# A change to a kernel

A Trainium2 kernel in Tile. Each change is traced through the code before it is run; then its result is given, and at the end why.

## The inputs

From the reference program:

~~~python
kernel_name = 'mk_adj_ffn_d2_adj_256_772a80'
~~~

The reference program's inputs, by name, type and shape:

~~~text
x: float32 [3327, 256]
adj: int32 [3327, 3327]
L0_gnn_W1: float32 [256, 256]
L0_gnn_b1: float32 [256]
L0_gnn_W2: float32 [256, 256]
L0_gnn_b2: float32 [256]
L0_gnn_W3: float32 [256, 256]
L0_gnn_b3: float32 [256]
L0_gnn_a: float32 [2, 256]
L0_ffn_gate_w: float32 [256, 16]
L0_ffn_gate_b: float32 [16]
L0_ffn_w1: float32 [16, 256, 512]
L0_ffn_w2: float32 [16, 256, 512]
L0_ffn_w3: float32 [16, 512, 256]
L1_gnn_W: float32 [256, 256]
L1_gnn_a: float32 [512, 1]
L1_ffn_ln_w: float32 [256]
L1_ffn_ln_b: float32 [256]
L1_ffn_W: float32 [256, 256]
L1_ffn_b: float32 [256]
~~~

## The kernel

This version passes the check below. Parts that the changes do not touch are left out, as marked.

~~~python
from collections import deque
from contextlib import ExitStack
from functools import partial
from itertools import cycle
import concourse.bass as bass
import concourse.tile as tile
from concourse import mybir
from concourse.masks import make_identity
from concourse._compat import with_exitstack
F32 = mybir.dt.float32
I32 = mybir.dt.int32
BF16 = mybir.dt.bfloat16
FP8 = mybir.dt.float8e4
AF = mybir.ActivationFunctionType
ALU = mybir.AluOpType
AX = mybir.AxisListType
PSUM = bass.MemoryType.PSUM
P = 128
ALPHA = 0.2
EPS = 1e-5
N_STEPS = 30
S = 100.0
G = 4
MOST = 6
@with_exitstack
def gat_moe_gat_recurrent_ffn(ctx: ExitStack, tc: tile.TileContext, a: dict, out: bass.AP):
    nc = tc.nc
    N, D = a["x"].shape
    KD = D // P
    NT = (N + P - 1) // P
    NP = NT * P
    PAIRS = NT // 2
    REST = N - 2 * P * (PAIRS - 1)
    assert NT % 2 == 0 and N == NP - 1
    E = a["gate_w"].shape[1]
    HID = a["w1"].shape[2]
    FH = HID // P
    assert D == 2 * P and KD == 2
    groups = [range(t, min(t + G, NT)) for t in range(0, NT, G)]
    groups0 = [range(0, 4), range(4, 10), range(10, 16), range(16, 22), range(22, 26)]
    groups1 = [range(max(t - 2, 0), t + 2) for t in range(0, NT, G)]
    groups2 = [range(t, min(t + 3, NT)) for t in range(0, NT, 3)]
    assert groups0[-1][-1] == NT - 1
    def rows(t):
        return P if t < NT - 2 else (REST + 1 - t % 2) // 2
    def spread(n):
        cut = n - n % 16
        return [r for r in ((0, cut), (cut, n)) if r[0] < r[1]]
    def every_partition(ap, n):
        return bass.AP(tensor=ap.tensor, offset=ap.offset, ap=[[0, P], [1, n]])
    const = ctx.enter_context(tc.tile_pool(name="const", bufs=1))
    small = ctx.enter_context(tc.tile_pool(name="small", bufs=4))
    state = ctx.enter_context(tc.tile_pool(name="state", bufs=1))
    x = state.tile([P, NT, D], F32, name="x")
    nc.vector.memset(x[:, NT - 1, :], 0.0)
    if REST < P:
        nc.vector.memset(x[:, NT - 2, :], 0.0)
    def move_pairs(dram, tile, c0, c1, into_dram):
        def move(dst, src):
            nc.sync.dma_start(*((dst, src) if into_dram else (src, dst)))
        full = min(c1, PAIRS - 1)
        if full > c0:
            move(
                dram[c0 * 2 * P : full * 2 * P, :].rearrange("(t p b) d -> p t (b d)", p=P, b=2),
                tile[:, : 2 * (full - c0), :].rearrange("p (t b) d -> p t (b d)", b=2),
            )
        if c1 == PAIRS:
            base, last = (PAIRS - 1) * 2 * P, 2 * (PAIRS - 1 - c0)
            for r0, r1 in spread(REST // 2):
                move(
                    dram[base + 2 * r0 : base + 2 * r1, :].rearrange("(p b) d -> p (b d)", b=2),
                    tile[r0:r1, last : last + 2, :].rearrange("p b d -> p (b d)"),
                )
            if REST % 2:
                move(dram[base + REST - 1 : base + REST, :], tile[REST // 2 : REST // 2 + 1, last, :])
    for ts in groups:
        move_pairs(a["x"], x[:, ts[0] : ts[-1] + 1, :], ts[0] // 2, (ts[-1] + 1) // 2, False)
    ident = const.tile([P, P], F32, name="ident")
    make_identity(nc, ident)
    neg_half = const.tile([P, MOST], F32, name="neg_half")
    nc.vector.memset(neg_half, -0.5)
    real = const.tile([P, 1], F32, name="real")
    nc.gpsimd.iota(
        real, pattern=[[0, 1]], base=rows(NT - 1), channel_multiplier=-1, allow_small_or_imprecise_dtypes=True
    )
    nc.vector.tensor_scalar(real, real, 0.0, None, op0=ALU.is_gt)
    def inverse(src, scale=1.0):
        n = len(src)
        mv = small.tile([P, MOST, 2], F32, name="mv")
        for j in range(n):
            st = small.tile([P, 6], F32, name="st")
            nc.vector.bn_stats(st, src[j])
            nc.vector.bn_aggr(mv[:, j, :], st)
        ve = small.tile([P, MOST], F32, name="ve")
        nc.vector.tensor_scalar(ve[:, :n], mv[:, :n, 1], EPS, 1.0 / scale**2, op0=ALU.add, op1=ALU.mult)
        r = small.tile([P, MOST], F32, name="rstd")
        power = nc.gpsimd.tensor_tensor(r[:, :n], ve[:, :n], neg_half[:, :n], ALU.pow)
        return r, mv, power.ins
    def normalized(src, dst, scale=1.0):
        r, mv, power = inverse(src, scale)
        for j in range(len(src)):
            nc.vector.tensor_scalar(
                dst[j], src[j], mv[:, j, 0:1], r[:, j : j + 1], op0=ALU.subtract, op1=ALU.mult
            )
        return power
    def without_mean(wv, n_out, ones, p):
        for k in range(KD):
            nc.tensor.matmul(p[:, :n_out], lhsT=ones, rhs=wv[:, k, :], start=(k == 0), stop=(k == KD - 1))
        for k in range(KD):
            nc.vector.scalar_tensor_tensor(
                wv[:, k, :], p[:, :n_out], -1.0 / D, wv[:, k, :], op0=ALU.mult, op1=ALU.add
            )
    def turned(two, work, ps):
        pt = ps.tile([P, 2, KD, P], F32, name="bank")
        hT = work.tile([P, 2, KD, P], F32, name="hT")
        for j in range(2):
            for k in range(KD):
                nc.tensor.transpose(pt[:, j, k, :], two[:, j, k * P : (k + 1) * P], ident)
        nc.scalar.copy(hT, pt)
        return hT
    def project(groups, wv, n_out, finish, work, ps, ps_p, aside, raw=True):
        pending = None
        def products(hT, t, r):
            for j in range(2):
                p = ps_p()
                for k in range(KD):
                    nc.tensor.matmul(
                        p[:, :n_out], lhsT=hT[:, j, k, :], rhs=wv[:, k, :], start=(k == 0), stop=(k == KD - 1)
                    )
                finish(t + j, p, *([r[:, j : j + 1]] if raw else []))
        for ts in groups:
            n = len(ts)
            tiles = [x[:, t, :] for t in ts]
            if raw:
                r, _, power = inverse(tiles)
            else:
                xn = work.tile([P, G, D], F32, name="xn")
                power = normalized(tiles, [xn[:, j, :] for j in range(n)])
            aside(ts, power)
            for j0 in range(0, n, 2):
                hT = turned(x[:, ts[j0] : ts[j0] + 2, :] if raw else xn[:, j0 : j0 + 2, :], work, ps)
                if pending:
                    products(*pending)
                pending = hT, ts[j0], r[:, j0 : j0 + 2] if raw else None
        products(*pending)
    class Scores:
        def __init__(self, pool, heads, s=None):
            self.s = pool.tile([P, NT, 2, heads], F32, name="s") if s is None else s
            self.row = pool.tile([P, NT, heads], F32, name="row")
            self.full = pool.tile([P, NT, heads], F32, name="full")
            self.part = pool.tile([P, NT, heads], F32, name="part")
            self.minus = pool.tile([P, NT, heads], F32, name="minus")
        def finish(self, t0, t1):
            nc.scalar.activation(self.full[:, t0:t1], self.s[:, t0:t1, 1], AF.Exp)
            nc.scalar.activation(self.part[:, t0:t1], self.s[:, t0:t1, 1], AF.Exp, scale=ALPHA)
            nc.scalar.activation(self.row[:, t0:t1], self.s[:, t0:t1, 0], AF.Exp, scale=1.0 - ALPHA)
            nc.vector.tensor_scalar(self.minus[:, t0:t1], self.part[:, t0:t1], -1.0, None, op0=ALU.mult)
    quick = []
    def attend(sc, wh, heads, row_groups, per_bank, finish, finished, pools, later, spread, leave=False):
        work, rows_p, ps_r, ps_o = pools
        W = wh.shape[3]
        most = max(len(ts) for ts in row_groups)
        parts = [(ts, h) for ts in row_groups for h in range(heads)]
        queue, by_dma, room = spread
        factors = dram.tile([NT * heads, P], F32, name=f"factors{heads}")
        def put_factors():
            p = ps_r.tile([P, 512], F32, name="bank")[: NT * heads, :P]
            nc.tensor.transpose(p, sc.row.rearrange("p t h -> p (t h)"), ident)
            lines = room()[: NT * heads, :P]
            nc.vector.tensor_copy(lines, p)
            queue.dma_start(factors, lines)
        def row_factors(ts, h):
            rb = rows_p.tile([P, most * P], F32, name="rb")
            if parts.index((ts, h)) >= by_dma:
                here = factors[ts[0] * heads + h : ts[0] * heads + h + 1, :]
                queue.dma_start(
                    rb[:, : len(ts) * P].rearrange("p (c q) -> p c q", q=P),
                    bass.AP(tensor=here.tensor, offset=here.offset, ap=[[0, P], [heads * P, len(ts)], [1, P]]),
                )
                return rb
            for c0 in range(0, len(ts), 4):
                some = ts[c0 : c0 + 4]
                p = ps_r.tile([P, 4, P], F32, name="bank")
                for c, t in enumerate(some):
                    nc.tensor.matmul(
                        p[:, c, :], lhsT=sc.row[:, t, h : h + 1].to_broadcast([P, P]), rhs=ident,
                        start=True, stop=True,
                    )
                nc.scalar.copy(
                    rb[:, c0 * P : (c0 + len(some)) * P], p[:, : len(some), :].rearrange("p c q -> p (c q)")
                )
            return rb
        def close(ts, h, po):
            for c, t in enumerate(ts):
                pr = rows(t)
                r = small.tile([P, 1], F32, name="r")
                nc.vector.reciprocal(r[:pr], po[c][:pr, W - 1 : W])
                finish(t, pr, h, po[c][:pr, : W - 1], r[:pr])
                yield
            if h == heads - 1:
                yield from finished(ts)
        closing = iter(())
        following = row_factors(*parts[0])
        for k, (ts, h) in enumerate(parts):
            n = len(ts)
            rb = following
            acc = [ps_o.tile([P, 512], F32, name=f"acc{q}") for q in range((n + per_bank - 1) // per_bank)]
            po = [acc[c // per_bank][:, (c % per_bank) * W : (c % per_bank + 1) * W] for c in range(n)]
            for j in range(NT):
                if j == 2 and k == 0:
                    put_factors()
                if j == (4 if k + 1 >= by_dma else NT // 2) and k + 1 < len(parts):
                    following = row_factors(*parts[k + 1])
                e = work.tile([P, most * P], F32, name="e")
                nc.scalar.activation(
# ... lines 216 to 218 left out
                pT = work.tile([P, most * P], F32, name="pT")
                masked = nc.vector.scalar_tensor_tensor(
                    pT[:, : n * P], e[:, : n * P], sc.part[:, j, h : h + 1],
                    adjT[:, j // 2, ts[0] * P : (ts[-1] + 1) * P, j % 2], op0=ALU.add, op1=ALU.mult,
                )
                for c in range(n):
                    nc.tensor.matmul(
                        po[c], lhsT=pT[:, c * P : (c + 1) * P], rhs=wh[:, j, h, :],
                        start=(j == 0 and c % per_bank == 0), stop=(j == NT - 1),
                        skip_group_check=True,
                    )
                if j >= 2 and (next(closing, later) is later and later and later[0] in quick or later and j % 2 == 0):
                    later.popleft()(masked.ins)
            for _ in closing:
                pass
            while later and later[0] in quick:
                later.popleft()(None)
            closing = close(ts, h, po)
        if leave:
            return closing
        for _ in closing:
            pass
        while later:
            later.popleft()(None)
    graph = ctx.enter_context(tc.tile_pool(name="graph", bufs=1))
    adj_pairs = graph.tile([P, PAIRS, NP], BF16, name="adjT")
    adjT = adj_pairs.bitcast(FP8).rearrange("p c (i b) -> p c i b", b=2)
    def take_graph(ts, behind):
        b = in_bytes
        first, n = ts[0] * P, len(ts) * P
        pieces = [(0, n, N + 1)]
        if first + n == NP:
            pieces = [(0, n - 2, N + 1), (n - 2, n - 1, N)]
            nc.sync.dma_start(b[n - 2 : n, :], no_row.bitcast(FP8))
        for r0, r1, w in pieces:
            with tc.issue_after(behind):
                behind = nc.gpsimd.dma_start(
                    b[r0:r1, :w],
                    bass.AP(
                        tensor=a["adj"].tensor, offset=a["adj"].offset + (first + r0) * N, ap=[[N, r1 - r0], [1, w]]
                    ),
                ).ins
        pairs = b.bitcast(BF16)[:n].rearrange("(c p i) n -> c i p n", p=P, i=2)
        for c in range(len(ts) // 2):
            for i in range(2):
                t = ts[0] + 2 * c + i
                nc.sync.dma_start(adj_pairs[:, :, t * P : (t + 1) * P], pairs[c, i], transpose=True)
        return behind
    CAP = NT * P
    SLOTS = (2 * N - E) // P + E
    ALWAYS = (2 * N + E * P // 2) // P + 2
    dram = ctx.enter_context(tc.tile_pool(name="dram", bufs=1, space=bass.MemoryType.DRAM))
    lists = dram.tile([E * CAP, 2], F32, name="lists")
    table_x = dram.tile([NP, D], F32, name="table_x")
    given = dram.tile([2 * NP + SLOTS * P, D], F32, name="given")
    in_bytes = dram.tile([MOST * P, NP], FP8, name="in_bytes")
    no_row = dram.tile([2, NP // 4], F32, name="no_row")
    rec = ctx.enter_context(tc.tile_pool(name="rec", bufs=1))
    lw = rec.tile([P, KD], F32, name="lw")
    lb = rec.tile([P, KD], F32, name="lb")
    fb = rec.tile([P, D], F32, name="fb")
    ones_r = rec.tile([P, P], F32, name="ones_r")
    def layer1_parameters():
        for dst, src in (
            (wv1[:, :, 2:], a["gW"].rearrange("(k p) c -> p k c", p=P)),
            (va.rearrange("p s d -> p (s d)"), every_partition(a["ga"], 2 * D)),
            (fW, a["fWT"].rearrange("(k p) d -> p k d", p=P)),
            (lw, a["ln_w"]),
            (lb, a["ln_b"]),
            (fb, every_partition(a["fb"], D)),
        ):
            tc.keep_in_program_order(nc.scalar.dma_start(dst, src))
        nc.vector.memset(ones_r, 1.0)
    def score_vectors():
        for k in range(KD):
            for s in range(2):
                tc.keep_in_program_order(
                    nc.vector.scalar_tensor_tensor(
                        prod, wv1[:, k, 2:], 1.0, va[:, s, :], op0=ALU.mult, op1=ALU.mult,
                        accum_out=wv1[:, k, s : s + 1],
                    )
                )
    with ExitStack() as moe:
        route_p = moe.enter_context(tc.tile_pool(name="route", bufs=1))
        ones = route_p.tile([P, P], F32, name="ones")
        nc.vector.memset(ones, 1.0)
        before = route_p.tile([P, P], F32, name="before")
        part = route_p.tile([P, 1], F32, name="part")
        rank = route_p.tile([P, 1, E], F32, name="rank")
        region = route_p.tile([P, 1, E], F32, name="region")
        pair = route_p.tile([P, NT, 2, 2], F32, name="pair")
        seen = route_p.tile([P, NT + 1, E], F32, name="seen")
        nc.vector.memset(seen[:, 0, :], 0.0)
        gw = route_p.tile([P, KD, E], F32, name="gate_w")
        gb = route_p.tile([P, 1, E], F32, name="gate_b")
        H = 2
        C = D // H
        keep = moe.enter_context(tc.tile_pool(name="keep0", bufs=1))
        wh = keep.tile([P, NT, H, C + 1], F32, name="wh")
        sc = Scores(keep, H)
        ps = moe.enter_context(tc.tile_pool(name="ps0", bufs=4, space=PSUM))
        ps_o = moe.enter_context(tc.tile_pool(name="ps0o", bufs=2, space=PSUM))
        nc.vector.memset(wh[:, :, :, C : C + 1], 1.0)
        def bank():
            return ps.tile([P, 512], F32, name="bank")
        with ExitStack() as pre:
            work = pre.enter_context(tc.tile_pool(name="work0", bufs=2))
            hold = pre.enter_context(tc.tile_pool(name="hold0", bufs=1))
            zero = hold.tile([P, E * CAP * 2 // P], F32, name="zero")
# ... lines 328 to 332 left out
            def once(name, shape, src):
                t = hold.tile(shape, F32, name=name)
                nc.gpsimd.dma_start(t, src)
                return t
            w1 = once("gw1", [P, H, D], a["W1"].rearrange("(h c) d -> c h d", c=P))
            w2 = once("gw2", [P, H, D], a["W2"].rearrange("(h c) d -> c h d", c=P))
# ... lines 339 to 342 left out
            wv = hold.tile([P, KD, D + 2 * H], F32, name="wv")
# ... lines 344 to 353 left out
            shift = hold.tile([P, 2, H], F32, name="shift")
# ... lines 355 to 363 left out
            def split0(t, p):
                nc.vector.tensor_tensor(
                    wh[:, t, :, :C], p[:, :D].rearrange("p (h c) -> p h c", h=H),
                    b3.rearrange("p (h c) -> p h c", h=H), ALU.add,
                )
                nc.vector.tensor_tensor(
                    sc.s[:, t], p[:, D : D + 2 * H].rearrange("p (s h) -> p s h", h=H), shift, ALU.add
                )
                if t % G == G - 1 or t == NT - 1:
                    sc.finish(t - t % G, t + 1)
            behind = None
            def first_rows(ts, power):
                nonlocal behind
                behind = power
                if ts is groups[3]:
                    take_graph(groups0[0], behind)
# ... lines 380 to 384 left out
            nc.gpsimd.dma_start(gb[:, 0, :], every_partition(a["gate_b"], E))
            def numbers(dst, pattern, base, step):
                nc.gpsimd.iota(
                    dst, pattern=pattern, base=base, channel_multiplier=step, allow_small_or_imprecise_dtypes=True
                )
# ... lines 390 to 396 left out
            )
        def add_scaled(t, pr, h, po, r):
            xs = x[:pr, t, h * C : (h + 1) * C]
            nc.vector.scalar_tensor_tensor(xs, po, r, xs, op0=ALU.mult, op1=ALU.add)
        run = moe.enter_context(tc.tile_pool(name="edge0", bufs=3))
        rows_p = moe.enter_context(tc.tile_pool(name="rows0", bufs=2))
        gate = moe.enter_context(tc.tile_pool(name="gate", bufs=1))
        turn = moe.enter_context(tc.tile_pool(name="turn", bufs=2))
        def route(ts):
# ... lines 406 to 422 left out
            def wide(col):
                return col[:, :n, None].to_broadcast(whole)
            def gtile(name):
                return gate.tile([P, MOST, E], F32, name=name)[:, :n, :]
            def gcol(name):
                return gate.tile([P, MOST], F32, name=name)
            logit, one, two, tmp = gtile("logit"), gtile("one"), gtile("two"), gtile("tmp")
            nc.vector.tensor_tensor(logit, pg, gb.to_broadcast(whole), ALU.add)
            def best(hot, m, r):
                nc.vector.tensor_reduce(m[:, :n], logit, AX.X, ALU.max)
                nc.vector.tensor_tensor(hot, logit, wide(m), ALU.is_equal)
                nc.vector.tensor_tensor(hot, hot, rank.to_broadcast(whole), ALU.mult)
                nc.vector.tensor_reduce(r[:, :n], hot, AX.X, ALU.max)
                nc.vector.tensor_tensor(hot, hot, wide(r), ALU.is_equal)
# ... lines 437 to 457 left out
            at = gate.tile([P, 2, MOST], F32, name="at")
            ati = gate.tile([P, 2, MOST], I32, name="ati")
# ... lines 460 to 473 left out
            def list_tokens(j, t, s, behind):
# ... lines 475 to 480 left out
                if behind:
                    tc.add_manual_dep(
# ... lines 483 to 496 left out
                def piece(behind):
                    if next(pieces, pieces) is not pieces:
                        later.appendleft(piece)
                quick.append(piece)
                later.append(piece)
        FIRST = 16
        EARLY = groups0[2][-1] + 1
        assert EARLY < NT - 1 and (2 * P * EARLY - E * (P - 1)) / P >= FIRST
        SETS = 3
        BLOCKS = 4
        BLOCK = E * NT // BLOCKS
        assert BLOCK * BLOCKS == E * NT and BLOCK <= P
        hold = moe.enter_context(tc.tile_pool(name="hold1", bufs=1))
        table = hold.tile([1, 2, SLOTS], I32, name="table")
        used = hold.tile([1, 1], I32, name="used")
        which = hold.tile([P, SLOTS], I32, name="which")
        to = hold.tile([P, SLOTS], I32, name="to")
        weight = hold.tile([P, SLOTS], F32, name="weight")
        taken = hold.tile([E, 1], F32, name="taken")
        first_set = hold.tile([P, 3 * KD * HID], F32, name="first_set")
        row = gate.tile([P, MOST, D], F32, name="row")
        listed = row.rearrange("p j d -> p (j d)")[:BLOCK, : BLOCKS * P * 2]
        listed = listed.rearrange("c (b p k) -> c b p k", b=BLOCKS, k=2)
        begin = hold.tile([P, BLOCKS], F32, name="begin")
        numbers(begin, [[BLOCK * P, BLOCKS]], 0, P)
        two = rec.tile([P, 2, SLOTS], F32, name="prod")
        numbers(two[:, 0, :], [[1, SLOTS]], 0, 0)
        numbers(two[:, 1, :], [[P, SLOTS]], 2 * NP, 1)
        cnt = hold.tile([E, 6], F32, name="cnt")
        cnti = hold.tile([E, 1], I32, name="cnti")
        vec = hold.tile([E, 3], F32, name="vec")
        nc.vector.tensor_copy(vec[:, 0:1], part[:E])
        room_m = rec.tile([P, 2, SLOTS], F32, name="bb")
        room_r = rec.tile([P, 3, SLOTS], F32, name="fW")
        room_p = rec.tile([P, BLOCKS, SLOTS], F32, name="va")
        room_t = rec.tile([P, 2, SLOTS], F32, name="wc")
        def find_tiles(end, s0, n):
            here = slice(s0, s0 + n)
            nc.sync.dma_start(
                listed.rearrange("c b p k -> c b (p k)"), lists.rearrange("(b c p) k -> c b (p k)", c=BLOCK, p=P)
            )
            pc = bank()
            nc.tensor.matmul(pc[:E, 0:1], lhsT=seen[:, end, :], rhs=ones[:, 0:1], start=True, stop=True)
            nc.vector.tensor_copy(cnt[:, 0:1], pc[:E, 0:1])
            nc.vector.tensor_scalar(cnt[:, 1:2], pc[:E, 0:1], float(P - 1 if s0 else 0), None, op0=ALU.add)
            nc.vector.tensor_copy(cnti, cnt[:, 1:2])
            nc.vector.tensor_scalar(cnti, cnti, 7, None, op0=ALU.arith_shift_right)
# ... lines 544 to 546 left out
            yield
            nc.tensor.matmul(pc[:E, 1:2], lhsT=before[:E, :E], rhs=cnt[:, 2:3], start=True, stop=True)
            if s0:
                nc.tensor.matmul(pc[0:1, 2:3], lhsT=cnt[:, 2:3], rhs=ones[:E, 0:1], start=True, stop=True)
                nc.vector.tensor_copy(used, pc[0:1, 2:3])
            nc.vector.tensor_copy(cnt[:, 3:4], pc[:E, 1:2])
# ... lines 553 to 558 left out
            yield
            tile_no = two[:, 0, :n]
            mine = room_m[:E, :, :n]
            nc.vector.tensor_scalar(mine[:, 0, :], tile_no[:E], cnt[:, 4:5], None, op0=ALU.is_ge)
# ... lines 563 to 565 left out
            if s0:
                nc.vector.tensor_tensor(cnt[:, 3:4], cnt[:, 3:4], taken, ALU.subtract)
            nc.vector.tensor_scalar(vec[:, 1:2], part[:E], float(CAP), None, op0=ALU.mult)
            nc.vector.scalar_tensor_tensor(
                vec[:, 1:2], cnt[:, 3:4], -float(P), vec[:, 1:2], op0=ALU.mult, op1=ALU.add
# ... lines 571 to 574 left out
            yield
            pq = bank()[:, : 3 * n].rearrange("p (q s) -> p q s", q=3)
            for q in range(3):
                nc.tensor.matmul(
                    pq[:, q, :], lhsT=vec[:, q : q + 1].to_broadcast([E, P]), rhs=mine[:, 1, :], start=True, stop=True
                )
            nc.vector.tensor_copy(table[:, 0, here], pq[0:1, 0, :])
# ... lines 582 to 594 left out
            valid = rowf[:, 2, :]
            nc.vector.tensor_scalar(valid, rowf[:, 1, :], part[:, 0:1], None, op0=ALU.is_gt)
            yield
            pick = room_p[:BLOCK, :, :n]
            for b in range(BLOCKS):
                nc.vector.tensor_scalar(
                    pick[:, b, :], rowf[:BLOCK, 0, :], begin[:BLOCK, b : b + 1], None, op0=ALU.is_equal
                )
            yield
            pw = bank()[:, : 2 * n].rearrange("p (k s) -> p k s", k=2)
            for k in range(2):
                for b in range(BLOCKS):
                    nc.tensor.matmul(
                        pw[:, k, :], lhsT=listed[:, b, :, k], rhs=pick[:, b, :], start=(b == 0), stop=(b == BLOCKS - 1)
                    )
            second, tof, spare = room_t[:, 0, :n], room_t[:, 1, :n], two[:, 1, here]
            nc.vector.tensor_scalar(second, pw[:, 0, :], float(NP), -float(NP), op0=ALU.is_ge, op1=ALU.mult)
            nc.vector.tensor_tensor(which[:, here], second, pw[:, 0, :], ALU.add)
            nc.vector.tensor_copy(weight[:, here], pw[:, 1, :])
            nc.vector.tensor_tensor(tof, pw[:, 0, :], spare, ALU.subtract)
            nc.vector.tensor_tensor(tof, tof, valid, ALU.mult)
            nc.vector.tensor_tensor(to[:, here], tof, spare, ALU.add)
        places = []
        def gathered(s):
            if s % 3 == 0 or s == ALWAYS:
                places.append(rows_p.tile([P, MOST * P], F32, name="rb"))
            row = places[-1][:, (s % 3) * D : (s % 3 + 1) * D]
            nc.gpsimd.indirect_dma_start(
                out=row, out_offset=None, in_=table_x[: EARLY * P, :] if s < FIRST else table_x,
                in_offset=bass.IndirectOffsetOnAxis(ap=which[:, s : s + 1], axis=0),
            )
            return row
        behind = None
        sets = [first_set]
        def matrices(s):
            if s == 1:
                sets.append(keep.tile([P, NT * H * (C + 1)], F32, name="wh"))
            size = 3 * KD * HID
            if s % SETS == 0:
                m = first_set
            else:
                m = sets[1][:, (s % SETS - 1) * size : (s % SETS) * size]
            third = size // 3
            return (
                m[:, :third].rearrange("p (k h) -> p k h", k=KD),
                m[:, third : 2 * third].rearrange("p (k h) -> p k h", k=KD),
# ... lines 641 to 643 left out
        def weights(s):
            nonlocal behind
            with tc.issue_after(behind) if behind else ExitStack():
                e, new = nc.values_load_multi_w_load_instructions(
                    table[0:1, 0:2, s], engines=[mybir.EngineType.SP], min_val=0, max_val=E - 1,
                    skip_runtime_bounds_check_because="numbers of experts, and 0 or 1",
                )[1]
            kw = {} if s < SETS or s in fresh else {"cond": new}
            if s < SETS:
                ew[s] = matrices(s)
            w1, w2, w3 = ew[s % SETS]
            nc.sync.dma_start(w1, a["w1"][bass.ds(e, 1)].rearrange("e (k p) h -> p (e k) h", p=P), **kw)
            nc.sync.dma_start(w2, a["w2"][bass.ds(e, 1)].rearrange("e (k p) h -> p (e k) h", p=P), **kw)
            behind = nc.sync.dma_start(w3, a["w3"][bass.ds(e, 1)].rearrange("e (f p) o -> p (e f) o", p=P), **kw).ins
        def recurrence_parameters(bank):
            pb = bank()[:, :D]
            for k in range(KD):
                nc.tensor.matmul(
                    pb, lhsT=lb[:, k : k + 1].to_broadcast([P, P]), rhs=fW[:, k, :], start=(k == 0), stop=(k == KD - 1)
                )
            nc.vector.tensor_tensor(bb, pb, fb, ALU.add)
            nc.vector.tensor_scalar(bb, bb, S, None, op0=ALU.mult)
            pc = bank()[:, :D]
            for k in range(KD):
                nc.vector.tensor_scalar(wc[:, k, :], fW[:, k, :], lw[:, k : k + 1], None, op0=ALU.mult)
                nc.tensor.matmul(pc, lhsT=ones_r, rhs=wc[:, k, :], start=(k == 0), stop=(k == KD - 1))
            for k in range(KD):
                nc.vector.scalar_tensor_tensor(wc[:, k, :], pc, -1.0 / D, wc[:, k, :], op0=ALU.mult, op1=ALU.add)
                nc.vector.tensor_scalar(wc[:, k, :], wc[:, k, :], S, None, op0=ALU.mult)
        def features_first(row):
            pt = ps_o.tile([P, 512], F32, name="acc0")[:, :D].rearrange("p (k q) -> p k q", k=KD)
            hT = turn.tile([P, 2, KD, P], F32, name="hT")[:, 0]
            for k in range(KD):
                nc.tensor.transpose(pt[:, k, :], row[:, k * P : (k + 1) * P], ident)
            nc.scalar.copy(hT, pt)
            return hT
        def product(hT, w):
            p = bank().rearrange("p (f q) -> p f q", f=FH)
            for f in range(FH):
                for k in range(KD):
                    nc.tensor.matmul(
                        p[:, f, :], lhsT=w[:, k, f * P : (f + 1) * P], rhs=hT[:, k, :],
                        start=(k == 0), stop=(k == KD - 1),
                    )
            return p
        def edge(name):
            return run.tile([P, MOST * P], F32, name=name)[:, :HID].rearrange("p (f q) -> p f q", f=FH)
        ahead = deque()
        def results(s, hidT):
            w3 = ew[s % SETS][2]
            po = ps_o.tile([P, 512], F32, name="acc1")[:, :D]
            for f in range(FH):
                nc.tensor.matmul(po, lhsT=hidT[:, f, :], rhs=w3[:, f, :], start=(f == 0), stop=(f == FH - 1))
            y0 = 6 * KD * HID + s % 2 * D
            y = sets[1][:, y0 : y0 + D]
            nc.vector.tensor_scalar(y, po, weight[:, s : s + 1], None, op0=ALU.mult)
            put = nc.gpsimd.indirect_dma_start(
                out=given, out_offset=bass.IndirectOffsetOnAxis(ap=to[:, s : s + 1], axis=0), in_=y, in_offset=None
            )
            tc.declare_no_dep(put.ins, group="given", reason="no two results have the same row")
            tc.add_to_no_dep_group("given", put.ins)
        def work_off(s0, s1, aside):
            hT = features_first(ahead.popleft())
            made = None
            for s in range(s0, s1 + 1):
# ... lines 709 to 717 left out
                if s < s1:
# ... lines 719 to 722 left out
                    nc.scalar.activation(act, pa, AF.Silu)
                    next(aside, None)
                    pb = product(hT, ew[s % SETS][1])
                    made = edge("pT")
# ... lines 727 to 731 left out
                if s + SETS - 1 < s1:
                    weights(s + SETS - 1)
                next(aside, None)
        def begin_tiles():
            yield from find_tiles(EARLY, 0, FIRST)
            yield
            weights(0)
        later = deque()
        closing = attend(
            sc, wh, H, groups0, 3, add_scaled, route, (run, rows_p, ps, ps_o), later,
            (nc.sync, 4, lambda: first_set), True,
        )
        ahead.append(gathered(3))
        weights(1)
        def aside():
            for _ in closing:
                if later:
                    later.popleft()(None)
                yield
            while later:
                for _ in range(min(2, len(later))):
                    later.popleft()(None)
                yield
            yield from find_tiles(NT, FIRST, SLOTS - FIRST)
        prod = rec.tile([P, D], F32, name="prod")
        fW = rec.tile([P, KD, D], F32, name="fW")
        wc = rec.tile([P, KD, D], F32, name="wc")
        bb = rec.tile([P, D], F32, name="bb")
        wv1 = rec.tile([P, KD, D + 2], F32, name="wv1")
        va = rec.tile([P, 2, D], F32, name="va")
# ... lines 762 to 772 left out
    kept = dram.tile([NP, D], F32, name="kept")
    steps = ctx.enter_context(tc.tile_pool(name="steps", bufs=2))
    ps = ctx.enter_context(tc.tile_pool(name="ps2", bufs=2, space=PSUM))
    with ExitStack() as st:
        keep = st.enter_context(tc.tile_pool(name="keep2", bufs=1))
        s_wh = keep.tile([P, NT, 1, D + 3], F32, name="s_wh")
        wh = s_wh[:, :, :, 2:]
        sc = Scores(keep, 1, s_wh[:, :, 0, 0:2].rearrange("p t (s h) -> p t s h", h=1))
        work = st.enter_context(tc.tile_pool(name="work2", bufs=2))
        ps_o = st.enter_context(tc.tile_pool(name="ps2o", bufs=2, space=PSUM))
        names = cycle(("th", "z", "zT"))
        def add_results(some):
            for ts in some:
                n, two = len(ts), []
                for k in range(2):
                    here = slice(k * NP + ts[0] * P, k * NP + (ts[-1] + 1) * P)
                    two.append(steps.tile([P, G, D], F32, name=next(names))[:, :n, :])
                    nc.sync.dma_start(two[k], given[here, :].rearrange("(t p) d -> p t d", p=P))
                here = x[:, ts[0] : ts[-1] + 1, :]
                for k in range(2):
                    nc.vector.tensor_tensor(here, here, two[k], ALU.add)
        without_mean(wv1, D + 2, ones_r, ps.tile([P, 512], F32, name="bank"))
        recurrence_parameters(lambda: ps.tile([P, 512], F32, name="bank"))
        add_results(groups1[:3])
        tc.keep_in_program_order(nc.vector.memset(wh[:, :, :, D : D + 1], 1.0))
        count = 1
        def spot():
            nonlocal count
            count += 1
            return ps_o.tile([P, 512], F32, name=f"acc{count % 3}")
        def split1(t, p, r):
            nc.scalar.activation(s_wh[:, t, 0, : D + 2], p[:, : D + 2], AF.Copy, scale=r)
            for ts in groups1:
                if t == ts[-1]:
                    sc.finish(ts[0], t + 1)
        project(
            groups1, wv1, D + 2, split1, work, ps, spot,
            lambda ts, power: add_results(groups1[groups1.index(ts) + 3 :][:1]),
        )
        nc.vector.tensor_scalar(wh[:, NT - 1], wh[:, NT - 1], real[:, 0:1], None, op0=ALU.mult)
        run = st.enter_context(tc.tile_pool(name="edge2", bufs=3))
        rows_p = st.enter_context(tc.tile_pool(name="rows2", bufs=2))
        fin = st.enter_context(tc.tile_pool(name="fin2", bufs=2))
        def add_elu(t, pr, h, po, r):
            low = fin.tile([P, D], F32, name="low")
            high = fin.tile([P, D], F32, name="high")
            nc.vector.tensor_scalar(low[:pr], po, r, 0.0, op0=ALU.mult, op1=ALU.min)
            nc.vector.tensor_scalar(high[:pr], po, r, 0.0, op0=ALU.mult, op1=ALU.max)
            nc.scalar.activation(low[:pr], low[:pr], AF.Exp)
            nc.vector.scalar_tensor_tensor(high[:pr], low[:pr], -1.0, high[:pr], op0=ALU.add, op1=ALU.add)
            nc.vector.tensor_tensor(x[:pr, t, :], x[:pr, t, :], high[:pr], ALU.add)
        def begin_state(ts):
            here = slice(ts[0] * P, (ts[-1] + 1) * P)
            nc.sync.dma_start(kept[here, :].rearrange("(t p) d -> p t d", p=P), x[:, ts[0] : ts[-1] + 1, :])
            yield
            tiles = [x[:, t, :] for t in ts]
            normalized(tiles, tiles, S)
        attend(
            sc, wh, 1, groups2, 1, add_elu, begin_state, (run, rows_p, ps, ps_o), deque(),
            (nc.sync, 1, lambda: fin.tile([P, D], F32, name="low")),
        )
    with ExitStack() as st:
        ps_t = st.enter_context(tc.tile_pool(name="ps3t", bufs=2, space=PSUM))
        turns = cycle((ps, ps_t))
        ps_o = st.enter_context(tc.tile_pool(name="ps3o", bufs=2, space=PSUM))
        last_p = st.enter_context(tc.tile_pool(name="last", bufs=2))
        def inv_norm(stats, n):
            v = small.tile([P, G, 2], F32, name="v")
            for j in range(n):
                nc.vector.bn_aggr(v[:, j, :], stats[:, j, :])
            r = small.tile([P, G], F32, name="rr")
            nc.gpsimd.tensor_scalar(r[:, :n], v[:, :n, 1], EPS, None, op0=ALU.add)
            nc.gpsimd.tensor_tensor(r[:, :n], r[:, :n], neg_half[:, :n], ALU.pow)
            return r
        def turn_group(ts):
            n = len(ts)
            hs = x[:, ts[0] : ts[0] + n, :]
            th = steps.tile([P, G, D], F32, name="th")
            z = steps.tile([P, G, D], F32, name="z")
            nc.scalar.activation(th[:, :n, :], hs, AF.Tanh, scale=1.0 / S)
            nc.gpsimd.tensor_tensor(th[:, :n, :], th[:, :n, :], hs, ALU.add)
            nc.scalar.activation(z[:, :n, :], th[:, :n, :], AF.Silu, scale=1.0 / S)
            stats = small.tile([P, G, 6], F32, name="stats")
            pool = next(turns)
            pt = [pool.tile([P, 2, KD, P], F32, name="bank") for _ in range(0, n, 2)]
            for j in range(n):
                nc.vector.bn_stats(stats[:, j, :], z[:, j, :])
                for k in range(KD):
                    tc.keep_in_program_order(
                        nc.tensor.transpose(pt[j // 2][:, j % 2, k, :], z[:, j, k * P : (k + 1) * P], ident)
                    )
            return pt, stats
        def next_state(step, ts, pt, stats):
            n = len(ts)
            hs = x[:, ts[0] : ts[0] + n, :]
            rr = inv_norm(stats, n)
            zT = steps.tile([P, G, KD, P], F32, name="zT")
            for c in range(n // 2):
                nc.scalar.copy(zT[:, 2 * c : 2 * c + 2, :, :], pt[c])
            po = ps_o.tile([P, G, D], F32, name="po")
            for j in range(n):
                for k in range(KD):
                    tc.keep_in_program_order(
                        nc.tensor.matmul(
                            po[:, j, :], lhsT=zT[:, j, k, :], rhs=wc[:, k, :],
                            start=(k == 0), stop=(k == KD - 1),
                        )
                    )
            for j in range(n):
                nc.vector.scalar_tensor_tensor(
                    x[:, ts[0] + j, :], po[:, j, :], rr[:, j : j + 1], bb, op0=ALU.mult, op1=ALU.add
                )
            if step == N_STEPS - 1:
                here = slice(ts[0] * P, (ts[-1] + 1) * P)
                old = last_p.tile([P, G, D], F32, name="old")
                nc.sync.dma_start(old[:, :n, :], kept[here, :].rearrange("(t p) d -> p t d", p=P))
                nc.vector.scalar_tensor_tensor(hs, hs, 1.0 / S, old[:, :n, :], op0=ALU.mult, op1=ALU.add)
                move_pairs(out, hs, ts[0] // 2, (ts[-1] + 1) // 2, True)
        parts = [(step, ts) for step in range(N_STEPS) for ts in groups]
        for i in range(0, len(parts), 2):
            two = [part + turn_group(part[1]) for part in parts[i : i + 2]]
            for part in two:
                next_state(*part)
_OUT = ((3327, 256), "float32")
def kernel(**inputs):
    import numpy as _np
    import concourse.bacc as _bacc
    import concourse.tile as _tile
    from concourse import mybir as _mybir
    from concourse.bass_utils import run_bass_kernel_spmd as _run
    def halves(v):
        return v.reshape(2, 128).T
    laid_out = {
        "x": inputs["x"],
        "adj": inputs["adj"],
        "W1": inputs["L0_gnn_W1"],
        "b1": halves(inputs["L0_gnn_b1"]),
        "W2": inputs["L0_gnn_W2"],
        "b2": halves(inputs["L0_gnn_b2"]),
        "W3T": inputs["L0_gnn_W3"].T,
        "b3": inputs["L0_gnn_b3"],
        "aT": inputs["L0_gnn_a"].T,
        "gate_w": inputs["L0_ffn_gate_w"],
        "gate_b": inputs["L0_ffn_gate_b"],
        "w1": inputs["L0_ffn_w1"],
        "w2": inputs["L0_ffn_w2"],
        "w3": inputs["L0_ffn_w3"],
        "gW": inputs["L1_gnn_W"],
        "ga": inputs["L1_gnn_a"].reshape(-1),
        "ln_w": halves(inputs["L1_ffn_ln_w"]),
        "ln_b": halves(inputs["L1_ffn_ln_b"]),
        "fWT": inputs["L1_ffn_W"].T,
        "fb": inputs["L1_ffn_b"],
    }
    nc = _bacc.Bacc("TRN2", target_bir_lowering=False, num_devices=1)
    arrays, args = {}, {}
    for name, v in laid_out.items():
        v = _np.ascontiguousarray(v)
        arrays[f"in_{name}_dram"] = v
        args[name] = nc.dram_tensor(f"in_{name}_dram", v.shape, _mybir.dt.from_np(v.dtype), kind="ExternalInput").ap()
    out = nc.dram_tensor("out_0_dram", _OUT[0], _mybir.dt.from_np(_np.dtype(_OUT[1])), kind="ExternalOutput").ap()
    with _tile.TileContext(nc) as tc:
        gat_moe_gat_recurrent_ffn(tc, args, out)
    r = _run(nc, [arrays], core_ids=[0])
    return r.results[0]["out_0_dram"]
~~~

## The check

Each version is built for the chip and then run in the instruction-level simulator with its race detector on. The run must end, and the outputs must be finite and agree with the reference within bounds. A version can fail by a data race, a semaphore race, a deadlock, NaN or inf, wrong values, a read of memory that it has not written, or a refusal by the build. The simulator fills memory that was never written with NaN and refuses most reads of bytes that still belong to an earlier tile. Tile gives a tile its slot at its first write; tiles of one tag take their slots in the order in which the code first writes them, while other ready work may be reordered; a deadlock over slots is found when the kernel is built. The race detector takes semaphore waits and drains, with what follows from them, as order. Queue order serves between TensorE's matmuls and transposes, except in the row-tile case below; on another engine it does not order a compute instruction's write after an earlier compute instruction's read, whatever the distance. It also counts as data races, when nothing orders them, two engines on one PSUM bank and 32-partition quadrant, reads included; two matmuls from different row tiles of one tiling mode into one bank and quadrant; and two Pool instructions in which different Q7 cores both read or both write the same 16 partitions, the cores being counted from each operand's start partition. A wait on an engine's compute instruction covers its earlier compute instructions. Most reads of SBUF or PSUM bytes last written under another tensor's name are refused, padding included.

## Change 1, to the kernel above

~~~diff
--- before.py
+++ after.py
@@ -9,6 +9,7 @@
 from concourse._compat import with_exitstack
 F32 = mybir.dt.float32
 I32 = mybir.dt.int32
+I16 = mybir.dt.int16
 BF16 = mybir.dt.bfloat16
 FP8 = mybir.dt.float8e4
 AF = mybir.ActivationFunctionType
@@ -844,7 +845,9 @@
             nc.gpsimd.tensor_scalar(r[:, :n], v[:, :n, 1], EPS, None, op0=ALU.add)
             nc.gpsimd.tensor_tensor(r[:, :n], r[:, :n], neg_half[:, :n], ALU.pow)
             return r
-        def turn_group(ts):
+        apart = [dram.tile([G * P, 2, D], BF16, name=f"apart{q}") for q in range(2)]
+        spare_p = st.enter_context(tc.tile_pool(name="spare", bufs=2))
+        def activated(ts):
             n = len(ts)
             hs = x[:, ts[0] : ts[0] + n, :]
             th = steps.tile([P, G, D], F32, name="th")
@@ -853,28 +856,48 @@
             nc.gpsimd.tensor_tensor(th[:, :n, :], th[:, :n, :], hs, ALU.add)
             nc.scalar.activation(z[:, :n, :], th[:, :n, :], AF.Silu, scale=1.0 / S)
             stats = small.tile([P, G, 6], F32, name="stats")
-            pool = next(turns)
-            pt = [pool.tile([P, 2, KD, P], F32, name="bank") for _ in range(0, n, 2)]
             for j in range(n):
                 nc.vector.bn_stats(stats[:, j, :], z[:, j, :])
-                for k in range(KD):
-                    tc.keep_in_program_order(
-                        nc.tensor.transpose(pt[j // 2][:, j % 2, k, :], z[:, j, k * P : (k + 1) * P], ident)
-                    )
-            return pt, stats
-        def next_state(step, ts, pt, stats):
+            return z, stats
+        def turn_here(ts):
+            n = len(ts)
+            z, stats = activated(ts)
+            pool = next(turns)
+            zT = steps.tile([P, G, KD, P], F32, name="zT")
+            for c in range(n // 2):
+                pt = pool.tile([P, 2, KD, P], F32, name="bank")
+                for j in range(2):
+                    for k in range(KD):
+                        tc.keep_in_program_order(
+                            nc.tensor.transpose(pt[:, j, k, :], z[:, 2 * c + j, k * P : (k + 1) * P], ident)
+                        )
+                nc.scalar.copy(zT[:, 2 * c : 2 * c + 2, :, :], pt)
+            return lambda j, k: zT[:, j, k, :], stats
+        def turn_away(ts, q):
+            n = len(ts)
+            z, stats = activated(ts)
+            parts = spare_p.tile([P, G, 2, D], I16, name="parts")
+            nc.scalar.copy(parts[:, :n], z[:, :n].bitcast(I16).rearrange("p j (d b) -> p j b d", b=2))
+            nc.sync.dma_start(
+                apart[q][: n * P].rearrange("(j p) b d -> p j (b d)", p=P),
+                parts[:, :n].bitcast(BF16).rearrange("p j b d -> p j (b d)"),
+            )
+            zT = spare_p.tile([P, KD, G * P], F32, name="zTa")
+            nc.sync.dma_start(
+                zT.bitcast(BF16)[:, :, : n * 2 * P],
+                apart[q][: n * P].rearrange("t b d -> (t b) d"), transpose=True,
+            )
+            return lambda j, k: zT[:, k, j * P : (j + 1) * P], stats
+        def next_state(step, ts, zT, stats):
             n = len(ts)
             hs = x[:, ts[0] : ts[0] + n, :]
             rr = inv_norm(stats, n)
-            zT = steps.tile([P, G, KD, P], F32, name="zT")
-            for c in range(n // 2):
-                nc.scalar.copy(zT[:, 2 * c : 2 * c + 2, :, :], pt[c])
             po = ps_o.tile([P, G, D], F32, name="po")
             for j in range(n):
                 for k in range(KD):
                     tc.keep_in_program_order(
                         nc.tensor.matmul(
-                            po[:, j, :], lhsT=zT[:, j, k, :], rhs=wc[:, k, :],
+                            po[:, j, :], lhsT=zT(j, k), rhs=wc[:, k, :],
                             start=(k == 0), stop=(k == KD - 1),
                         )
                     )
@@ -888,11 +911,20 @@
                 nc.sync.dma_start(old[:, :n, :], kept[here, :].rearrange("(t p) d -> p t d", p=P))
                 nc.vector.scalar_tensor_tensor(hs, hs, 1.0 / S, old[:, :n, :], op0=ALU.mult, op1=ALU.add)
                 move_pairs(out, hs, ts[0] // 2, (ts[-1] + 1) // 2, True)
-        parts = [(step, ts) for step in range(N_STEPS) for ts in groups]
-        for i in range(0, len(parts), 2):
-            two = [part + turn_group(part[1]) for part in parts[i : i + 2]]
-            for part in two:
-                next_state(*part)
+        AWAY = (1, 3, 5)
+        parts = [(step, i) for step in range(N_STEPS) for i in range(len(groups))]
+        ready = {}
+        begun = cycle((0, 1))
+        def begin(at, away):
+            if at < len(parts) and (parts[at][1] in AWAY) == away:
+                ts = groups[parts[at][1]]
+                ready[at] = turn_away(ts, next(begun)) if away else turn_here(ts)
+        for at in range(-4, len(parts)):
+            begin(at + 4, True)
+            if at >= -1:
+                begin(at + 1, False)
+            if at >= 0:
+                next_state(parts[at][0], groups[parts[at][1]], *ready.pop(at))
 _OUT = ((3327, 256), "float32")
 def kernel(**inputs):
     import numpy as _np
~~~

### Trace

1. The diff, in order.
 - `I16` is a new dtype name.
 - `apart` is two DRAM tiles `[512, 2, 256]` BF16, tags `apart0` and `apart1`. `spare` is a new SBUF pool, bufs=2.
 - `activated` keeps th, z and `bn_stats`. The transposes leave it.
 - `turn_here` does the PE transposes into `bank` tiles and the copy into `zT` (steps, bufs=2) at once.
 - `turn_away` uses `parts` (I16), a store to `apart[q]`, and a transposing load into `zTa`.
 - `next_state` takes `zT(j, k)` and loses its copies.
 - The loop begins away groups four parts early and the others one early.

2. Shapes of `turn_away`. NT = 26, so `groups` has seven entries, with sizes 4,4,4,4,4,4,2. AWAY = (1, 3, 5) all have n = 4, so no slice of `parts`, `apart` or `zTa` is partial. `z[:, :n].bitcast(I16)` is [128, 4, 512], and `"p j (d b) -> p j b d"` gives [128, 4, 2, 256], the shape of `parts`.

3. Does the ScalarE copy change bits? Input and output are both I16. The Trainium skill's ScalarE page gives FP32 internal compute. Every 16-bit integer is exact in fp32 and returns as itself. The operands are SBUF, so the narrow PSUM write rule does not apply. Each half survives.

4. Layout through DRAM. The store `"(j p) b d -> p j (b d)"` puts token t = 128j + p at row t, half b. The load sees `"t b d -> (t b) d"`, [1024, 256], with row 2t + b. The destination is `zT.bitcast(BF16)[:, :, :1024]`, [128, 2, 1024]. `take_graph` fixes the convention: source [128, 13·128] into `adj_pairs[:, :, ...]`, so source column 128k + p goes to partition p, block k. Here half b of z[t, 128k+p] lands at bf16 column 2t + b of block k. The low half sits at the lower address in both places, so fp32 column t is z[t, 128k+p]. `zT[:, k, j * P : (j + 1) * P]` is then [feature, token], the same operand as `zT[:, j, k, :]` in the old form. For t = 511, b = 1 the column is 1023, the last one.

5. Legality of the transposing load. It is issued from `nc.sync`, with a 2-byte dtype, 1024 rows (a multiple of 16), an SBUF destination and no cast. All transposes in the kernel are on the sync queue, so the two-stream corruption in the skill's DMA page does not arise. The load reads what the store wrote on the same queue. That page says queue position does not order them, but `apart[q]` is a Tile tile, so the read-after-write gets a semaphore wait.

6. Do NaN bit patterns matter? The low half of a float, viewed as BF16, can have an all-ones exponent. The moves in that view are a plain DMA and a transposing DMA, with no dtype change, and no compute engine reads the halves as BF16. ScalarE reads them as I16 and TensorE as whole F32 words. Whether the simulator objects to such a pattern during a DMA is not settled by the printed lines; this stays a residual risk. The values that reach arithmetic are z itself, finite.

7. Loop order, first trips.
 - at=-3 begins part 1 away (q=0).
 - at=-1 begins 3 away (q=1), then 0 here.
 - at=0 runs part 0.
 - at=1 begins 5 away (q=0), then 2 here, then runs 1.
 - at=2 runs 2.
 - at=3 begins 4 here and runs 3.
 - at=4 begins 8 away (q=1) and runs 4.
 
 Every `ready.pop(at)` has an entry. In the last step `at < len(parts)` stops the starts at part 209, whose group 6 is begun at at=208.

8. Does an early start read stale x? Part 8 is group 1 of step 1, begun at at=4. Group 1 of step 0 was written in `next_state` at at=1. In general the last write precedes an away start by three trips and a here start by six. Tile orders the x write before the new Tanh read, and earlier reads before the write.

9. Three away parts against two `zTa` slots: a deadlock? At at=1 the `zTa` tiles of 1 and 3 are live when 5 is traced, before `next_state(1)`. The first write of the third tile is the transposing DMA, which must wait for part 1's matmuls. Those need `zTa` of part 1, `wc` and `po`. None depends on the third DMA: `po` is freed by earlier parts, `stats` of 1 is already there, and no sync instruction stands in `next_state(1)`. The ordered chain on TensorE holds the transposes of 2 and then the matmuls of 1, none reading part 5. Tile allots the slot at first write and may schedule those ahead. The wait resolves. At at=8 parts 8, 10 and 12 repeat the case identically.

10. Other slots.
 - `stats`, bufs=4: at at=1 the live ones are 1, 3, 5 and 2, exactly four, since 0 is consumed by `next_state(0)`. Part 4's comes after 1 and 2 are released.
 - `zT` in steps: parts 6 and 7 are both here, and 7 is begun before 6 runs; that makes two live, two slots.
 - `z`: freed by the statistics plus transposes or the I16 copy, none of which waits on a later part.
 - `parts`: freed by its store.
 - The store of 5 into `apart[0]` waits for the transposing read of part 1, which is not held by anything later.

11. PSUM. `ps` has 2 banks, `ps_t` 2, and `po` takes 4 KiB = 2 banks, twice: eight, as before. A group turned here takes its `bank` tiles from one pool, and each is released by its copy. A bank's four transposes precede `nc.scalar.copy(zT..., pt)` by dependency, so PE and ACT do not meet in a bank. All tiles are full 128×128, so there are no differing row tiles.

12. SBUF space. `spare` adds (4096 + 4096)·2 = 16 KiB. Beside it stand x at 26,624 B, `adjT` at 13·3328·2 = 86,528 B, steps 24,576 B, last 8,192 B, and rec, const and small at perhaps 15 to 20 KiB. The sum is below 185 KiB against about 208.

13. Names and Python. `return lambda j, k: zT[:, j, k, :], stats` parses as a pair, so `*ready.pop(at)` supplies two arguments. `parts` inside `turn_away` is local. Each call has its own `zT` in its closure.

14. First write before first read: `parts` is written whole by ScalarE, `apart[q]` whole by the store, and `zTa` whole by the transposing load. No padding is read.

15. Forecast. The riskiest access is the third `zTa` load of each step, closed by the slot being taken at first write and by `next_state(at)` needing nothing from it. The halves reassemble to exact floats under `take_graph`'s convention. The open points are how DMA treats NaN-looking halves and the larger row count. No printed line leads to a failure, so a pass is expected.

Verdict before the run: it passes the check (chance of passing: 70 in 100).

### Result

The version produced NaN or inf.

~~~text
NonfiniteError: parts_10297 has 497 nan elements, 0.1895904541015625%
~~~

## Trying a fix

Step 6 left this open. `parts` holds 128·4·2·256 = 262144 halves, and 497 is 0.18959 percent of them. About 131072 low halves over 256 gives 512 all-ones exponents, refused in the store's `bitcast(BF16)` view. The load's BF16 views repeat it, so all of these views need a two-byte integer type.

~~~diff
--- before.py
+++ after.py
@@ -846,5 +846,5 @@
             nc.gpsimd.tensor_tensor(r[:, :n], r[:, :n], neg_half[:, :n], ALU.pow)
             return r
-        apart = [dram.tile([G * P, 2, D], BF16, name=f"apart{q}") for q in range(2)]
+        apart = [dram.tile([G * P, 2, D], I16, name=f"apart{q}") for q in range(2)]
         spare_p = st.enter_context(tc.tile_pool(name="spare", bufs=2))
         def activated(ts):
@@ -881,9 +881,9 @@
             nc.sync.dma_start(
                 apart[q][: n * P].rearrange("(j p) b d -> p j (b d)", p=P),
-                parts[:, :n].bitcast(BF16).rearrange("p j b d -> p j (b d)"),
+                parts[:, :n].rearrange("p j b d -> p j (b d)"),
             )
             zT = spare_p.tile([P, KD, G * P], F32, name="zTa")
             nc.sync.dma_start(
-                zT.bitcast(BF16)[:, :, : n * 2 * P],
+                zT.bitcast(I16)[:, :, : n * 2 * P],
                 apart[q][: n * P].rearrange("t b d -> (t b) d"), transpose=True,
             )
~~~

The store, `apart` and both sides of the transposing load now carry I16, where no bit pattern is a NaN, and TensorE still reads whole finite F32 words. Sizes, layout and waits stay as they were. The new risk is that the transposing DMA may take only float two-byte types; the Trainium skill's DMA page names bf16 and fp16. A slot deadlock is already excluded by the build, but the run had also stopped before the later away parts, so a race is not. Chance of passing: 72 in 100.

The patched version passed the check.

The pass confirms that the BF16 views were the fault. The I16 patch, not run on a chip, quiets the check: the same bytes move as before, and nothing of the change is given up. No run tested a hunk alone, so that the load's views needed it too is not proven. All-ones exponents include infinities, so the 512 is slightly above the expected NaN count, about 508.

## Why change 1 failed

The deciding rule follows from the message and the passing run together: the simulator tests values under the dtype of the access, in a DMA too. Before the change z reached the transposes as whole F32 words, so no half of it was read as a float.

On a chip the Trainium skill's DMA page makes the default DMA operation a memcpy, with casts only where dtypes differ, so only the checker objects to the plain store (not run on a chip). For the transposing load that page lists bf16 and fp16 as its 2-byte dtypes, and a pass in the simulator does not show that a run on a chip takes I16. In the passing kernel `take_graph` also transposes bytes as BF16; there the adjacency bytes, likely zeros and ones in FP8, form finite pairs.

The trace in hindsight. Step 6 went wrong. It asked the right question, "Do NaN bit patterns matter?", then left it: "this stays a residual risk." It then leaned on the values that reach arithmetic, although the check lists NaN or inf as a failure of its own beside wrong values.

The count was available from the code before the run, and under such a check it makes failure on the first away group near certain. Step 3 had noted that the I16 copy preserves every half, which also preserves those patterns.

Step 4 used `take_graph` as the model for the layout without asking why BF16 was harmless there: its bytes are graph entries, not mantissas. Step 15 repeated the open point and still forecast a pass. Its sentence "No printed line leads to a failure" was false, since the store's `.bitcast(BF16)` is such a line, and it named the third `zTa` load as the riskiest access instead. The layout of step 4 and the order of steps 7 to 9 stand in the patched version, which passed with them unchanged.

To carry over. When a change splits fp32 words into 16-bit halves and moves them under a float dtype, count how many low halves have an all-ones exponent: a checker that tests values under the access's dtype sees them as NaN or, where the remaining bits are zero, as infinity, even in a plain copy.
